# A change to a kernel

A Trainium2 kernel in raw Bass. Each change is traced through the code before it is run; then its result is given, and at the end why.

## The inputs

From the reference program:

~~~python
kernel_name = 'mk_conv_preact_d2_conv_nchw512_r2_ba38c7'
~~~

The reference program's inputs, by name, type and shape:

~~~text
x: float32 [4, 256, 32, 32]
L0_conv_ln_w: float32 [256]
L0_conv_ln_b: float32 [256]
L0_conv_q_w: float32 [256, 256]
L0_conv_k_w: float32 [256, 256]
L0_conv_v_w: float32 [256, 256]
L0_conv_o_w: float32 [256, 256]
L0_conv_W1: float32 [8, 32, 32]
L0_conv_b1: float32 [8, 1, 32]
L0_conv_ttt_ln_w: float32 [8, 32]
L0_conv_ttt_ln_b: float32 [8, 32]
L0_conv_lr_w: float32 [8, 1, 256]
L0_conv_lr_b: float32 [8, 1, 1]
L0_conv_tok_idx_delta: float32 [16]
L0_conv_post_w: float32 [256]
L0_conv_post_b: float32 [256]
L1_conv_W: float32 [256, 281]
L1_conv_bias: float32 [256]
~~~

## The kernel

This version passes the check below. Parts that the changes do not touch are left out, as marked.

~~~python
from contextlib import ExitStack
import numpy as np
import concourse.bass as bass
from concourse import mybir
F32 = mybir.dt.float32
ALU = mybir.AluOpType
ACT = mybir.ActivationFunctionType
AX = mybir.AxisListType
ds = bass.ds
P = 128
B, C, H, W_ = 4, 256, 32, 32
N = H * W_
NT = B * N
J = C // P
NH, HD, CS = 8, 32, 16
NC = N // CS
E = 2
BLK = 512
NBLK = NT // BLK
PER = N // BLK
GROUP = 8
KS = 5
S = KS * KS
PAD = KS // 2
RB = 4
NRB = H // RB
XW = W_ + 2 * PAD
# ... lines 28 to 40 left out
def build(nc, x, out, wq, wk, wv, wo, wlr, wx, ws, params, consts, rope):
    ctx = ExitStack()
    with ctx:
        def sb(name, shape):
            return ctx.enter_context(nc.sbuf_tensor(name, shape, F32))
        def sem(name):
            return ctx.enter_context(nc.semaphore(name))
        X = sb("X", [P, J, NT])
        KP = sb("KP", [P, J, NT])
        QP = sb("QP", [P, J, NT])
        TK = sb("TK", [P, J, 2, NT])
        TT, KN = TK[:, :, 0, :], TK[:, :, 1, :]
# ... lines 53 to 57 left out
        def pcol(name, i=0, n=1, rows=P):
            at = PARAM_AT[name][0] + i
            return par[0:rows, at:at + n]
# ... lines 61 to 65 left out
        gn_a, gn_c = scol(B * J), scol(B * J)
# ... lines 67 to 101 left out
        PS = ctx.enter_context(nc.psum_tensor("PS", [P, 8, BLK], F32))
# ... lines 103 to 105 left out
        pick = sb("pick", [P, 4, P])
        def ccol(name, i=0, n=None, rows=P):
            at, w = CONST_AT[name]
            n = w - i if n is None else n
            return cst[0:rows, at + i:at + i + n]
        ident, mean_c, mean_g = ccol("ident"), ccol("mean_c"), ccol("mean_g")
        def group_norm(block, src, tag, extra_vector=None, extra_loads=None, have_stats=False):
            s_bn, s_mv, s_g1, s_gc, s_dev, s_g2, s_var, s_sd, s_r, s_a = (
                sem(f"{tag}_{n}") for n in ("bn", "mv", "g1", "gc", "dev", "g2", "var", "sd", "r", "a"))
            s_in = [sem(f"{tag}_in{b}") for b in range(B)]
            s_par = sem(f"{tag}_par")
# ... lines 117 to 122 left out
            def _(dve):
                for b in range(0 if have_stats else B):
                    for j in range(J):
                        if extra_loads:
                            dve.wait_ge(s_in[b], 16)
                        for h in range(PER):
                            nc.vector.bn_stats(
                                st[:, b, h, j, :],
                                src[:, j, b * N + h * BLK:b * N + (h + 1) * BLK]).then_inc(s_bn, 1)
# ... lines 132 to 145 left out
                nc.vector.tensor_tensor(gdev, gdev, gdev, ALU.mult).then_inc(s_dev, 1)
                dve.wait_ge(s_g2, 1)
                nc.vector.tensor_tensor(gdev, PS[:, 1, 0:B * J], g2[:, :, 1], ALU.add).then_inc(s_var, 1)
                dve.wait_ge(s_sd, 1)
                nc.vector.reciprocal(gn_a, gn_a).then_inc(s_r, 1)
                dve.wait_ge(s_r, 1)
                nc.vector.scalar_tensor_tensor(gn_c, g2[:, :, 0], -1.0, gn_a, ALU.mult, ALU.mult
# ... lines 153 to 162 left out
            def _(act):
# ... lines 164 to 167 left out
                nc.scalar.activation(gn_a, gdev, ACT.Sqrt, bias=eps5).then_inc(s_sd, 1)
        xv = x.rearrange("b (j p) n -> p j b n", p=P)
        carve = Carve()
        cosT, sinT = carve(N), carve(N)
        sq = carve(J, BLK)
        sd = carve(P)
# ... lines 174 to 179 left out
        s_k0 = sem("s_k0")
        s_pick = sem("pick_rows")
        s_wl0 = sem("wl_zero")
        s_w, s_rt, s_sp2 = sem("s_w"), sem("ropetab"), sem("spread_table")
        FIRST = CONST_AT["spread"][0]
        def first_loads(sp, s_in, s_par):
            sp.dma_start(X[:, :, 0:N], xv[:, :, 0, :]).then_inc(s_in[0], 16)
            sp.dma_start(par[:, :], params).then_inc(s_par, 16)
            sp.dma_start(cst[:, 0:FIRST], consts[:, 0:FIRST]).then_inc(s_par, 16)
            for b in range(1, B):
                sp.dma_start(X[:, :, b * N:(b + 1) * N], xv[:, :, b, :]).then_inc(s_in[b], 16)
# ... lines 191 to 198 left out
        with nc.Block() as block:
            s_d = sem("derive")
            def derive(dve, s_par):
# ... lines 202 to 207 left out
                nc.vector.tensor_scalar(neg_g, pcol("g", 0, E), -1.0, None, ALU.mult).then_inc(s_d, 1)
                nc.vector.tensor_tensor(bbg, pcol("bb", 0, E), pcol("g", 0, E), ALU.mult).then_inc(s_d, 1)
                nc.vector.tensor_tensor(g2row, pcol("g_row", 0, HD), pcol("g_row", 0, HD), ALU.mult
                                        ).then_inc(s_d, 1)
                n[0] = 3
                link(nc.vector.tensor_tensor(tok, ccol("inv_t"), pcol("delta", 0, CS), ALU.add))
                link(nc.vector.tensor_scalar(tok, tok, 0.0, None, ALU.max))
                link(nc.vector.tensor_tensor(
                    amask.rearrange("p (e t) -> p e t", e=E),
                    ccol("causal").rearrange("p (e t) -> p e t", e=E),
                    tok.unsqueeze(1).broadcast_to([P, E, CS]), ALU.mult))
                link(nc.vector.tensor_scalar(amask, amask, -1.0, None, ALU.mult))
                link(nc.vector.tensor_scalar(upd_mask, ccol("emask"), tok[:, CS - 1:CS], -1.0,
                                             ALU.mult, ALU.mult))
                link(nc.vector.tensor_scalar(ones_blk[:, :], ccol("chunk_ones"), tok[:, CS - 1:CS], -1.0,
                                             ALU.mult, ALU.mult))
                w1 = pcol("w1", 0, J * HD).rearrange("p (j d) -> p j d", d=HD)
                link(nc.vector.tensor_reduce(gdev[:, 0:J], w1, AX.X, ALU.add))
                link(nc.vector.tensor_reduce(gdev[:, J:J + 1], pcol("b1_row", 0, HD), AX.X, ALU.add))
                link(nc.vector.scalar_tensor_tensor(
                    w0.rearrange("p (j d) -> p j d", d=HD),
                    gdev[:, 0:J].unsqueeze(2).broadcast_to([P, J, HD]), -1.0 / HD, w1, ALU.mult, ALU.add))
                link(nc.vector.scalar_tensor_tensor(
                    b0, gdev[:, J:J + 1].broadcast_to([P, HD]), -1.0 / HD, pcol("b1_row", 0, HD),
                    ALU.mult, ALU.add))
            @block.gpsimd
            def _(pool):
# ... lines 235 to 238 left out
                pool.memset(pick[:, :, :], 0.0).then_inc(s_pick, 1)
                pool.wait_ge(s_pick, 1)
                for g in range(4):
                    pool.memset(pick[HD * g:HD * g + 1, g, :], 1.0).then_inc(s_pick, 1)
# ... lines 243 to 248 left out
        def layer_norm(tag, src, sq, sd, eps, w, b, scale, spread_bank, ready=None, sums=None, at=None):
            q = {n: sem(f"{tag}_{n}") for n in ("in", "mean", "xc", "sq", "var", "sd", "rs", "wide", "xh", "xn", "add",
                                               "addsq")}
            def tile(i, j):
                return src[:, j, ds((i if at is None else at[i]) * BLK, BLK)]
            def act_a(act, i):
                for j in range(J):
                    scale(act, i, j).then_inc(q["in"], 1)
            def pool_sum(pool, i, first):
                mean, there = value(pool, i + 0), value(pool, i * J + J)
                pool.wait_ge(s_k0, 2)
                pool.wait_ge(q["in"], there)
                if not first:
                    pool.wait_ge(q["mean"], mean)
                nc.gpsimd.tensor_tensor(sums[0], tile(i, 0), tile(i, 1), ALU.add).then_inc(q["add"], 1)
            def pool_sum_squares(pool, i, first):
                var, there = value(pool, i + 0), value(pool, i * J + J)
                pool.wait_ge(s_k0, 2)
                pool.wait_ge(q["sq"], there)
                if not first:
                    pool.wait_ge(q["var"], var)
                nc.gpsimd.tensor_tensor(sums[1], sq[:, 0, :], sq[:, 1, :], ALU.add).then_inc(q["addsq"], 1)
            def pe_mean(pe, i, first):
                if not first:
                    pe.wait_ge(q["xc"], i * J)
                if sums:
                    pe.wait_ge(q["add"], i + 1)
                    nc.tensor.matmul(PS[:, 0, :], mean_c, sums[0], start=True, stop=True
                                     ).then_inc(q["mean"], 1)
                    return
                pe.wait_ge(ready or q["in"], i * J + J)
                for j in range(J):
                    m = nc.tensor.matmul(PS[:, 0, :], mean_c, tile(i, j), start=(j == 0), stop=(j == J - 1))
                m.then_inc(q["mean"], 1)
            def dve_center(dve, i):
                dve.wait_ge(q["mean"], i + 1)
                for j in range(J):
                    nc.vector.tensor_tensor(tile(i, j), tile(i, j), PS[:, 0, :], ALU.subtract
                                            ).then_inc(q["xc"], 1)
            def act_square(act, i, first):
                if not first:
                    act.wait_ge(q["addsq" if sums else "var"], i + 0)
                for j in range(J):
                    act.wait_ge(s_k0, 2)
                    act.wait_ge(q["xc"], i * J + j + 1)
                    nc.scalar.activation(sq[:, j, :], tile(i, j), ACT.Square).then_inc(q["sq"], 1)
            def pe_var(pe, i, first):
                if not first:
                    pe.wait_ge(q["xh"], i * J)
                if sums:
                    pe.wait_ge(q["addsq"], i + 1)
                else:
                    pe.wait_ge(q["sq"], i * J + J)
                parts = (sums[1],) if sums else (sq[:, 0, :], sq[:, 1, :])
                for k, v in enumerate(parts):
                    for g in range(4):
                        m = nc.tensor.matmul(PS[HD * g:HD * g + HD, 1, 0:P], mean_c[:, 0:HD],
                                             v[:, g * P:(g + 1) * P], start=(k == 0),
                                             stop=(k == len(parts) - 1), skip_group_check=True)
                m.then_inc(q["var"], 1)
            def act_sd(act, i, first):
                act.wait_ge(q["var"], i + 1)
                if not first:
                    act.wait_ge(q["wide"], i + 0)
                nc.scalar.activation(sd, PS[:, 1, 0:P], ACT.Sqrt, bias=eps).then_inc(q["sd"], 1)
            def dve_invert(dve, i):
                dve.wait_ge(q["sd"], i + 1)
                nc.vector.reciprocal(sd, sd).then_inc(q["rs"], 1)
            def pe_widen(pe, i, first):
                if first:
                    pe.wait_ge(s_pick, 5)
                pe.wait_ge(q["rs"], i + 1)
                if not first:
                    pe.wait_ge(q["xh"], i * J)
                for g in range(4):
                    m = nc.tensor.matmul(PS[:, spread_bank, g * P:(g + 1) * P], pick[:, g, :], sd,
                                         start=True, stop=True, skip_group_check=True)
                m.then_inc(q["wide"], 1)
            def dve_scale(dve, i):
                dve.wait_ge(q["wide"], i + 1)
                for j in range(J):
                    nc.vector.tensor_tensor(tile(i, j), tile(i, j), PS[:, spread_bank, :], ALU.mult
                                            ).then_inc(q["xh"], 1)
            def act_affine(act, i):
                for j in range(J):
                    act.wait_ge(s_k0, 2)
                    act.wait_ge(q["xh"], i * J + j + 1)
                    nc.scalar.activation(tile(i, j), tile(i, j), ACT.Identity, scale=pcol(w, j),
                                         bias=pcol(b, j)).then_inc(q["xn"], 1)
            return q, tile, act_a, pe_mean, dve_center, act_square, pe_var, act_sd, dve_invert, pe_widen, dve_scale, \
                act_affine, pool_sum, pool_sum_squares
        ga8 = sb("ga8", [P, 2, J, NBLK])
        def spread_gn(dve, s):
            for k, src in enumerate((gn_a, gn_c)):
                for j in range(J):
                    nc.vector.tensor_copy(
                        ga8[:, k, j, :].rearrange("p (b h) -> p b h", h=PER),
                        src.rearrange("p (b j) -> p b j", j=J)[:, :, j].unsqueeze(2).broadcast_to([P, B, PER])
                    ).then_inc(s, 1)
        s_sp, s_qperm = sem("gn_spread"), sem("qperm")
        with nc.Block() as block:
            q1, xt, act_a, pe_mean, dve_center, act_square, pe_var, act_sd, dve_invert, pe_widen, dve_scale, \
                act_affine, pool_sum, pool_sum_squares = \
                layer_norm("ln1", X, sq, sd, eps5, "ln_w", "ln_b",
                           lambda act, i, j: nc.scalar.activation(
                               X[:, j, ds(i * BLK, BLK)], X[:, j, ds(i * BLK, BLK)], ACT.Identity,
                               scale=ga8[:, 0, j, ds(i, 1)], bias=ga8[:, 1, j, ds(i, 1)]),
                           1, sums=(sum_x, sum_sq))
            s_proj, s_kc, s_ksw, s_ksin, s_rope, s_tt, s_lr, s_kperm, s_ttf, s_tr, s_sig, s_spread, s_lrh = (
                sem(n) for n in ("proj", "kc", "ksw", "ksin", "rope", "tt", "lr", "kperm", "ttf", "lr_tr", "sig",
                                 "lr_spread", "lr_h"))
            NPJ = 7
            def rate_rows(i):
                if isinstance(i, int) and i == 0:
                    return lrt[:, 0:P]
                return X[:, 0, ds((i - 1) * BLK, P)]
            @block.sync
            def _(sp):
                def permute(i, first):
                    if not first:
                        sp.wait_ge(s_kperm, i * 128)
                    sp.wait_ge(s_rope, i * 2 * J + J)
                    for k in range(J):
                        for a2 in range(2):
                            for e in range(E):
                                a = 2 * k + a2
                                r = 2 * HD * a2 + HD * e
                                sp.dma_start(KN[HD * a:HD * a + HD, e, ds(i * BLK, BLK)],
                                             KP[r:r + HD, k, ds(i * BLK, BLK)]).then_inc(s_kperm, 16)
                permute(0, True)
                with sp.Fori(1, NBLK) as i:
                    permute(i, False)
                sp.wait_ge(s_kperm, NBLK * 128)
                sp.wait_ge(s_sp2, 16)
            @block.tensor
            def _(pe):
                pe.wait_ge(s_w, 64)
                def proj(i, m, first):
                    if m < 2 * J:
                        lhs = lambda j: wkv[:, j, m * P:(m + 1) * P]
                    else:
                        lhs = lambda j: wvw[:, j, (m - 2 * J) * P:(m - 2 * J + 1) * P]
                    if not first:
                        if m < 2 * J:
                            pe.wait_ge(s_ksw, (i - 1) * (2 * J) + m + 1)
                        else:
                            pe.wait_ge(s_tt, (i - 1) * J + m - 2 * J + 1)
                        if m == 0:
                            pe.wait_ge(s_lr, i + 0)
                    for j in range(J):
                        mm = nc.tensor.matmul(PS[:, 2 + m, :], lhs(j), xt(i, j), start=(j == 0), stop=(j == J - 1))
                    mm.then_inc(s_proj, 1)
                def rates(i):
                    pe.wait_ge(s_ksw, value(pe, i * (2 * J) + 1))
                    for j in range(J):
                        for g in range(4):
                            mm = nc.tensor.matmul(PS[HD * g:HD * g + HD, 2, 0:P], wl[:, j, :],
                                                  xt(i, j)[:, g * P:(g + 1) * P], start=(j == 0),
                                                  stop=(j == J - 1), skip_group_check=True)
# ... lines 408 to 429 left out
                pe.wait_ge(q1["xh"], NBLK * J)
# ... lines 431 to 446 left out
            def _(dve):
                def rope_in(i, m, first):
# ... lines 449 to 453 left out
                    nc.vector.tensor_tensor(kc[:, t, :], PS[:, 2 + m, :], cosT[:, h], ALU.mult).then_inc(s_kc, 1)
                    nc.vector.stream_shuffle(ksw[:, t, :], PS[:, 2 + m, :], swap).then_inc(s_ksw, 1)
                def finish_target(i):
                    dve.wait_ge(s_kperm, i * 128 + 128)
                    for j in range(J):
                        dve.wait_ge(s_tt, i * J + j + 1)
                        nc.vector.scalar_tensor_tensor(TT[:, j, ds(i * BLK, BLK)], KN[:, j, ds(i * BLK, BLK)],
                                                       pcol("g", j), TT[:, j, ds(i * BLK, BLK)],
                                                       ALU.mult, ALU.add).then_inc(s_ttf, 1)
# ... lines 463 to 494 left out
            def _(pool):
                def rope_out(i, m):
# ... lines 497 to 502 left out
                    nc.gpsimd.tensor_tensor(ksw[:, t, :], ksw[:, t, :], sinT[:, h], ALU.mult).then_inc(s_ksin, 1)
                    pool.wait_ge(s_rt, 32)
                    pool.wait_ge(s_ksin, done)
                    nc.gpsimd.tensor_tensor(dst, ksw[:, t, :], kc[:, t, :], ALU.add).then_inc(s_rope, 1)
# ... lines 507 to 524 left out
            def _(act):
                def v_out(i, j):
                    act.wait_ge(s_proj, i * NPJ + 2 * J + j + 2)
                    nc.scalar.activation(TT[:, j, ds(i * BLK, BLK)], PS[:, 2 + 2 * J + j, :], ACT.Identity,
                                         scale=neg_g[:, j:j + 1], bias=bbg[:, j:j + 1]).then_inc(s_tt, 1)
# ... lines 530 to 587 left out
        sq, sd = carve(J, BLK), carve(P)
        spare = KP[:, :, :].rearrange("p j n -> p (j n)")[:, 3 * J * (H + 2 * PAD) * W_:]
        wxt = spare[:, 0:J * C].rearrange("p (j c) -> p j c", j=J)
        wsw = spare[:, J * C:J * C + C]
        s_w2 = sem("w2")
        s_pre, s_wo, s_o, s_oc, s_x1, s_st2 = (sem(n) for n in ("pre", "wo", "o", "oc", "x1", "stats2"))
        ORDER = [i * PER + h for h in range(PER) for i in range(B)]
        s_xr = [sem(f"xr{b}") for b in range(B)]
        def gain(act, i, j):
            return nc.scalar.activation(blk_of(TT[:, j, :], ORDER[i]), blk_of(TT[:, j, :], ORDER[i]), ACT.Identity,
                                        scale=pcol("g", j), bias=pcol("bb", j))
        q2, ot, act_a, pe_mean, dve_center, act_square, pe_var, act_sd, dve_invert, pe_widen, \
            dve_scale, act_affine, _, _ = \
            layer_norm("ln2", TT, sq, sd, eps6, "post_w", "post_b", gain,
                       4, ready=s_pre, at=ORDER)
        with nc.Block() as block:
            names = ("init wcopy bcopy kt2 qt2 qr kr tkh khx base qbase corr s1 am z p sq ss sz zc v sd r ts y yp m u u2 "
                     "yl c w yc gl upd attn zq sqq ssq sdq rq zn zt ot").split()
            q = {n: sem(f"scan_{n}") for n in names}
# ... lines 607 to 623 left out
            def _(pe):
                for k in range(J):
                    nc.tensor.matmul(PS[:, WB + k, 0:B * HD].rearrange("p (b d) -> p b d", b=B), ident,
                                     w0[:, k * HD:(k + 1) * HD].unsqueeze(1).broadcast_to([P, B, HD]),
                                     start=True, stop=True, skip_group_check=True)
                nc.tensor.matmul(PS[:, BB, 0:B * HD].rearrange("p (b d) -> p b d", b=B), ident,
                                 b0.unsqueeze(1).broadcast_to([P, B, HD]), start=True, stop=True,
                                 skip_group_check=True).then_inc(q["init"], 1)
                def base(n, p, ready, state):
# ... lines 633 to 637 left out
                    for b in range(B):
                        for k in range(J):
                            for a2 in range(2):
                                r, a = 2 * HD * a2, 2 * k + a2
                                mm = nc.tensor.matmul(
# ... lines 643 to 645 left out
                                    skip_group_check=True)
                    mm.then_inc(q["base"], 1)
                def grads(width, bank, p, part):
                    for b in range(B):
                        for a in range(4):
                            mm = nc.tensor.matmul(PS[HD * a:HD * a + HD, bank, b * width:b * width + HD],
# ... lines 652 to 654 left out
                                                  start=False, stop=True, skip_group_check=True)
                    return mm
                def update(p):
                    for b in range(B):
                        for a in range(4):
                            k, a2 = divmod(a, 2)
                            nc.tensor.matmul(PS[2 * HD * a2:2 * HD * a2 + 2 * HD, WB + k, b * HD:b * HD + HD],
                                             KHX[p][HD * a:HD * a + HD, b, :, :].rearrange("p e d -> p (e d)"),
                                             GL[p][HD * a:HD * a + HD, b, :],
                                             start=False, stop=True, skip_group_check=True)
                    for a in range(4):
                        rows = slice(HD * a, HD * a + HD)
                        mm = nc.tensor.matmul(PS[rows, BB, 0:B * HD], ones_blk[rows, rows],
                                              GL[p][rows, :, :].rearrange("p b d -> p (b d)"),
                                              start=False, stop=True, skip_group_check=True)
                    mm.then_inc(q["upd"], 1)
                def body(c, p):
# ... lines 672 to 694 left out
                    for b in range(B):
                        for k in range(J):
                            for a2 in range(2):
                                r, a = 2 * HD * a2, 2 * k + a2
                                mm = nc.tensor.matmul(
# ... lines 700 to 702 left out
                                    skip_group_check=True)
# ... lines 704 to 732 left out
            def _(dve):
# ... lines 734 to 740 left out
                def out_rows(c, p):
# ... lines 742 to 744 left out
                    nc.vector.tensor_tensor(ZQ[p], PS[:, QB[p], 0:B * HD].rearrange("p (b d) -> p b d", b=B),
                                            Bs[p], ALU.add).then_inc(q["zq"], 1)
                def out_var(c):
                    dve.wait_ge(q["sqq"], c + 1)
                    nc.vector.tensor_reduce(ssq, SQQ, AX.X, ALU.add).then_inc(q["ssq"], 1)
# ... lines 750 to 757 left out
                def body(c, p):
# ... lines 759 to 764 left out
                    nc.vector.tensor_tensor(Z1, zb, Bs[1 - p] if past(c, 1) else Bs[0], ALU.add
                                            ).then_inc(q["z"], 1)
                    dve.wait_ge(q["z"], c + 1)
                    nc.vector.tensor_tensor(PZ, Z1, g2row.unsqueeze(1).broadcast_to([P, B, HD]), ALU.mult
                                            ).then_inc(q["p"], 1)
                    nc.vector.tensor_reduce(sz, Z1, AX.X, ALU.add).then_inc(q["sz"], 1)
                    dve.wait_ge(q["sq"], c + 1)
                    nc.vector.tensor_reduce(ss, SQ, AX.X, ALU.add).then_inc(q["ss"], 1)
                    dve.wait_ge(q["sz"], c + 1)
                    nc.vector.scalar_tensor_tensor(ZC, bc(sz), -1.0 / HD, Z1, ALU.mult, ALU.add
# ... lines 775 to 779 left out
                    dve.wait_ge(q["sd"], c + 1)
                    dve.wait_ge(q["tkh"], c + 1)
                    nc.vector.tensor_tensor(TS, TKH[p][:, 0, :, :], bc(sd1), ALU.mult).then_inc(q["ts"], 1)
# ... lines 783 to 790 left out
                    nc.vector.tensor_tensor(YY[:, 0, :, :], PZ, TS, ALU.add).then_inc(q["y"], 1)
                    dve.wait_ge(q["y"], c + 1)
                    dve.wait_ge(q["zc"], c + 1)
                    nc.vector.tensor_tensor(YY[:, 1, :, :], YY[:, 0, :, :], ZC, ALU.mult).then_inc(q["yp"], 1)
                    dve.wait_ge(q["yp"], c + 1)
                    nc.vector.tensor_reduce(sums, YY.rearrange("p s b d -> p (s b) d"), AX.X, ALU.add
# ... lines 797 to 799 left out
                    nc.vector.scalar_tensor_tensor(
                        cc.rearrange("p s b -> p (s b)"), sums, -1.0 / HD,
                        lead.rearrange("p s b -> p (s b)"), ALU.mult, ALU.mult).then_inc(q["c"], 1)
                    dve.wait_ge(q["c"], c + 1)
                    nc.vector.tensor_tensor(WX, ZC, bc(cc[:, 1, :]), ALU.mult).then_inc(q["w"], 1)
                    dve.wait_ge(q["yl"], c + 1)
                    nc.vector.tensor_tensor(YC, YL, bc(cc[:, 0, :]), ALU.add).then_inc(q["yc"], 1)
                    dve.wait_ge(q["w"], c + 1)
                    dve.wait_ge(q["yc"], c + 1)
                    nc.vector.tensor_tensor(GL[p], WX, YC, ALU.add).then_inc(q["gl"], 1)
# ... lines 810 to 834 left out
                def statistics(i):
                    for m in range(J):
                        dve.wait_ge(s_x1, i * J + m + 1)
                        nc.vector.bn_stats(
                            stat.rearrange("p (k s) -> p k s", s=6)[:, ORDER[i] * J + m, :],
                            blk_of(KN[:, m, :], ORDER[i])).then_inc(s_st2, 1)
# ... lines 841 to 853 left out
            def _(pool):
                def blocks(c, p):
                    if past(c, 2):
                        pool.wait_ge(q["base"], c - 1)
                    nc.gpsimd.tensor_tensor(
                        KT2[p], chunk(KP, c).unsqueeze(2).broadcast_to([P, J * B, E, CS]),
                        ccol("emask_k").unsqueeze(1).unsqueeze(3).broadcast_to([P, J * B, E, CS]),
                        ALU.mult).then_inc(q["kt2"], 1)
# ... lines 862 to 866 left out
                def masks(c, p):
# ... lines 868 to 870 left out
                    nc.gpsimd.tensor_tensor(
                        AM[p].rearrange("p b s e t -> p (b s) e t"),
                        S1[p].unsqueeze(2).broadcast_to([P, 2 * B, E, CS]),
                        mask2.rearrange("p (k e t) -> p k e t", e=E, t=CS), ALU.mult).then_inc(q["am"], 1)
                def out_norm(c, p):
                    if past(c, 1):
                        pool.wait_ge(q["zt"], c + 0)
                    nc.gpsimd.tensor_tensor(ZN, ZQ[p], bc(sdq[1 - p]), ALU.mult).then_inc(q["zn"], 1)
                def body(c, p):
# ... lines 880 to 883 left out
                    nc.gpsimd.tensor_tensor(lead[:, 0, :], var1[p], lrh[:, ds(c, 1), :].squeeze(1), ALU.mult
                                            ).then_inc(q["u"], 1)
                    pool.wait_ge(q["u"], c + 1)
                    nc.gpsimd.tensor_tensor(lead[:, 1, :], var1[p], lead[:, 0, :], ALU.mult).then_inc(q["u2"], 1)
                    pool.wait_ge(q["y"], c + 1)
                    nc.gpsimd.tensor_tensor(YL, YY[:, 0, :, :], bc(lead[:, 0, :]), ALU.mult).then_inc(q["yl"], 1)
# ... lines 890 to 902 left out
                def pre(i):
                    for j in range(J):
                        pool.wait_ge(q2["in"], i * J + j + 1)
                        pool.wait_ge(s_qperm, 16 * 2 * J * E)
                        nc.gpsimd.tensor_tensor(blk_of(TT[:, j, :], ORDER[i]), blk_of(TT[:, j, :], ORDER[i]),
                                                blk_of(X[:, j, :], ORDER[i]), ALU.add).then_inc(s_pre, 1)
                def residual(i):
                    pool.wait_ge(s_xr[ORDER[i] // PER], 16)
                    for m in range(J):
                        pool.wait_ge(s_oc, i * J + m + 1)
                        nc.gpsimd.tensor_tensor(blk_of(KN[:, m, :], ORDER[i]), blk_of(X[:, m, :], ORDER[i]),
                                                blk_of(KN[:, m, :], ORDER[i]), ALU.add).then_inc(s_x1, 1)
# ... lines 915 to 929 left out
            def _(act):
# ... lines 931 to 938 left out
                def khx(c, p):
                    act.wait_ge(q["tkh"], c + 1)
                    for e in range(E):
                        kx = nc.scalar.activation(KHX[p][:, :, e, :], TKH[p][:, 1, :, :], ACT.Copy,
                                                  scale=upd_mask[:, e:e + 1])
# ... lines 944 to 949 left out
                def qt2(c, p):
                    if past(c, 2):
                        act.wait_ge(q["qbase"], c - 1)
                    for e in range(E):
                        a = nc.scalar.activation(QT2[p][:, :, e, :], chunk(QP, c), ACT.Copy,
                                                 scale=ccol("emask_k", e, 1))
# ... lines 956 to 965 left out
                def out_sd(c, p):
# ... lines 967 to 969 left out
                    nc.scalar.activation(sdq[1 - p], ssq, ACT.Sqrt, bias=eps6, scale=1.0 / HD).then_inc(q["sdq"], 1)
# ... lines 971 to 975 left out
                def body(c, p):
# ... lines 977 to 979 left out
                    nc.scalar.activation(sd1, ss, ACT.Sqrt, bias=eps6, scale=1.0 / HD).then_inc(q["sd"], 1)
                    if past(c, 1):
                        act.wait_ge(q["u2"], c + 0)
                    nc.scalar.activation(var1[p], ss, ACT.Identity, bias=eps6, scale=1.0 / HD).then_inc(q["v"], 1)
# ... lines 984 to 1029 left out
                act_square(act, 0, True)
                out_store(NC - 4)
                out_sd(NC - 2, 0)
                out_square(NC - 1, 1)
                out_store(NC - 3)
                out_sd(NC - 1, 1)
                act_sd(act, 0, True)
                out_store(NC - 2)
                act_square(act, 1, False)
                act_affine(act, 0)
                out_store(NC - 1)
                act.wait_ge(q["ot"], NC)
                for i in range(NBLK):
                    follow(i)
                output(NBLK - 1)
            @block.sync
            def _(sp):
                for k in range(J):
                    for a2 in range(2):
                        for e in range(E):
                            a = 2 * k + a2
                            r = 2 * HD * a2 + HD * e
                            sp.dma_start(X[HD * a:HD * a + HD, e, :], QP[r:r + HD, k, :]).then_inc(s_qperm, 16)
                sp.dma_start(wsm[:, :, :], wo).then_inc(s_wo, 16)
                sp.wait_ge(s_qperm, 16 * 2 * J * E)
                sp.wait_ge(q["tkh"], NC)
                for b in range(B):
                    sp.dma_start(KN[:, :, b * N:(b + 1) * N], xv[:, :, b, :]).then_inc(s_xr[b], 16)
                sp.wait_ge(q["qbase"], NC)
                sp.dma_start(wxt, wx).then_inc(s_w2, 16)
                sp.dma_start(wsw[0:S, :], ws).then_inc(s_w2, 16)
        with nc.Block() as block:
            group_norm(block, KN, "gn2", have_stats=True)
        flat = lambda t: t[:, :, :].rearrange("p j n -> p (j n)")
        NXP = J * XW * W_
        XP = [flat(KP)[:, s * NXP:(s + 1) * NXP].rearrange("p (j r x) -> p j r x", j=J, x=W_)
              for s in range(3)]
        NG = NRB * KS * XW
        GW = KS * W_
        G = flat(QP)[:, 0:NG]
        STAGES = [(NRB * KS, XW, 16, 20), (NRB * KS, 20, 8, 12), (NRB * KS, 12, 4, 8),
                  (NRB * KS, 8, 2, 6), (NRB * KS, 6, 1, KS)]
        FIRST_BIT = 2
        carve = Carve()
        DST, SRC = [], [G.rearrange("p (r w) -> p r w", w=XW)]
        at = [flat(QP), NG]
        for k, (r, w, _, kept) in enumerate(STAGES):
            n = r * kept
            if at[1] + n > J * NT:
                at = [TT[:, 0, :], 0]
            DST.append(at[0][:, at[1]:at[1] + n].rearrange("p (r w) -> p r w", w=kept))
            if k + 1 < len(STAGES):
                SRC.append(at[0][:, at[1]:at[1] + n].rearrange("p (r w) -> p r w", w=STAGES[k + 1][1]))
            at[1] += n
        TMP = [flat(X)[:, k * 2048:k * 2048 + r * kept].rearrange("p (r w) -> p r w", w=kept)
               for k, (r, w, _, kept) in zip((0, 1, 2, 0, 1), STAGES)]
        YB = [TT[:, 1, s * 2048:(s + 1) * 2048].rearrange("p (k n) -> p k n", k=PER * J)
              for s in range(2)]
        DN = carve(NRB, S)
        DSQ = carve(NRB, S)
        nrm = carve(NRB)
        DT = carve(N)
        ov = out.rearrange("b (j p) n -> p j b n", p=P)
        with nc.Block() as block:
            (s_pad, s_xg, s_gram, s_gs, s_tmp, s_st, s_dsq, s_dss, s_dsd, s_dr, s_dn, s_dt, s_dtc,
             s_conv, s_relu, s_y) = (
                sem(n) for n in ("pad", "xg", "gram", "gs", "btmp", "bstage", "dsq", "dss", "dsd", "dr",
                                 "dn", "dt", "dtc", "conv", "relu", "yfin"))
            s_out = [sem(f"out{s}") for s in range(2)]
            s_ylast = sem("ylast")
            NS = len(STAGES)
            CV = PER * J
            CB = (2, 3, 6, 7)
            @block.sync
            def _(sp):
                def store(b, p, h):
                    if b == B - 1 and h == PER - 1:
                        sp.wait_ge(s_ylast, 1)
                        sp.wait_ge(s_y, b * CV + (h + 1) * J - 1)
                    else:
                        sp.wait_ge(s_y, b * CV + (h + 1) * J)
                    for o in range(J):
                        sp.dma_start(ov[:, o, ds(b, 1), h * BLK:(h + 1) * BLK].rearrange("p b n -> p (b n)"),
                                     YB[p][:, h * J + o, :]).then_inc(s_out[p], 16)
                for b in range(B):
                    for h in range(PER):
                        store(b, b % 2, h)
                for p in range(2):
                    sp.wait_ge(s_out[p], 16 * CV * B // 2)
            @block.gpsimd
            def _(pool):
                for p in range(3):
                    nc.gpsimd.memset(XP[p][:, :, 0:PAD, :], 0.0)
                    nc.gpsimd.memset(XP[p][:, :, XW - PAD:XW, :], 0.0)
                g3 = G.rearrange("p (r x) -> p r x", x=XW)
                nc.gpsimd.memset(g3[:, :, 0:PAD], 0.0)
                nc.gpsimd.memset(g3[:, :, XW - PAD:XW], 0.0).then_inc(s_pad, 1)
                def fin(b, p, k):
                    h, o = divmod(k, J)
                    pool.wait_ge(s_relu, b * CV + k + 1)
                    nc.gpsimd.tensor_tensor(YB[p][:, k, :], YB[p][:, k, :],
                                            KN[:, o, ds(b * N + h * BLK, BLK)], ALU.add).then_inc(s_y, 1)
                for b in range(B):
                    for k in range(CV - (b == B - 1)):
                        fin(b, b % 2, k)
            @block.tensor
            def _(pe):
                pe.wait_ge(s_w2, 32)
                pe.wait_ge(s_pad, 1)
                def gram(b):
                    pe.wait_ge(s_xg, b * J + J)
                    for g in range(NRB // 2):
                        if b or g >= 2:
                            pe.wait_ge(s_gs, b * (NRB // 2) + g - 1)
                        for rb in (2 * g, 2 * g + 1):
                            for j in range(J):
                                for r in range(RB):
                                    row = RB * rb + r
                                    mm = nc.tensor.matmul(
                                        PS[W_ * r:W_ * r + W_, g % 2, (rb % 2) * GW:(rb % 2 + 1) * GW],
                                        XP[b % 3][:, j, PAD + row, :],
                                        XP[b % 3][:, j, row:row + KS, :].rearrange("p r x -> p (r x)"),
                                        start=(j == 0), stop=(j == J - 1), skip_group_check=True)
                        mm.then_inc(s_gram, 1)
                def conv(b, k):
                    h, o = divmod(k, J)
                    if b:
                        pe.wait_ge(s_relu, (b - 1) * CV + k + 1)
                    for j in range(J):
                        nc.tensor.matmul(PS[:, CB[k], :], wxt[:, j, o * P:(o + 1) * P],
                                         XP[b % 3][:, j, PAD + 16 * h:PAD + 16 * h + 16, :].rearrange(
                                             "p r x -> p (r x)"), start=(j == 0), stop=False)
                def turn(b):
                    pe.wait_ge(s_dn, b + 1)
                    if b:
                        pe.wait_ge(s_dtc, b * 2)
                    for rb in range(NRB):
                        tr = nc.tensor.transpose(PS[0:S, 4 + rb // 4, (rb % 4) * P:(rb % 4 + 1) * P],
                                                 DN[:, rb, :], ident)
                        if rb % 4 == 3:
                            tr.then_inc(s_dt, 1)
                def described(b, k):
                    h, o = divmod(k, J)
                    pe.wait_ge(s_dtc, b * 2 + h + 1)
                    nc.tensor.matmul(PS[:, CB[k], :], wsw[0:S, o * P:(o + 1) * P],
                                     DT[0:S, h * BLK:(h + 1) * BLK], start=False, stop=True
                                     ).then_inc(s_conv, 1)
                gram(0)
                for b in range(B):
                    if b + 1 < B:
                        gram(b + 1)
                    conv(b, 0)
                    conv(b, 1)
                    turn(b)
                    conv(b, 2)
                    described(b, 0)
                    described(b, 1)
                    conv(b, 3)
                    described(b, 2)
                    described(b, 3)
            @block.vector
            def _(dve):
                def body(b, first):
                    for k, (r, w, sh, kept) in enumerate(STAGES):
                        if k == 0:
                            dve.wait_ge(s_gs, b * (NRB // 2) + NRB // 2)
                        else:
                            dve.wait_ge(s_st, b * NS + k)
                        nc.vector.tensor_scalar(TMP[k], SRC[k][:, :, sh:sh + kept], ccol("shift_on", FIRST_BIT + k, 1), None,
                                                ALU.mult).then_inc(s_tmp, 1)
                        dve.wait_ge(s_tmp, b * NS + k + 1)
                        nc.vector.scalar_tensor_tensor(DST[k], SRC[k][:, :, 0:kept], ccol("shift_off", FIRST_BIT + k, 1),
                                                       TMP[k], ALU.mult, ALU.add).then_inc(s_st, 1)
                    dve.wait_ge(s_st, b * NS + NS)
                    D = DST[-1].rearrange("p (a r) w -> p a (r w)", r=KS)
                    nc.vector.tensor_tensor(DSQ, D, D, ALU.mult).then_inc(s_dsq, 1)
                    dve.wait_ge(s_dsq, b + 1)
                    nc.vector.tensor_reduce(nrm, DSQ, AX.X, ALU.add).then_inc(s_dss, 1)
                    dve.wait_ge(s_dsd, b + 1)
                    nc.vector.reciprocal(nrm, nrm).then_inc(s_dr, 1)
                    dve.wait_ge(s_dr, b + 1)
                    if not first:
# ... lines 1212 to 1217 stand in the diff
                k = CV - 1
                dve.wait_ge(s_relu, B * CV)
                nc.vector.tensor_tensor(YB[1][:, k, :], YB[1][:, k, :], KN[:, J - 1, NT - BLK:NT], ALU.add
# ... lines 1221 to 1230 stand in the diff
                            bias=gn_c[:, b * J + j:b * J + j + 1]).then_inc(s_xg, 1)
                def evacuate(b):
                    if b:
                        act.wait_ge(s_st, (b - 1) * NS + 1)
                    for g in range(NRB // 2):
                        act.wait_ge(s_gram, b * (NRB // 2) + g + 1)
                        nc.scalar.activation(
                            G.rearrange("p (a r x) -> p a r x", a=NRB, x=XW)[:, 2 * g:2 * g + 2, :, PAD:PAD + W_]
                            .rearrange("p a r x -> p (a r) x"),
                            PS[:, g % 2, 0:2 * GW].rearrange("p (r x) -> p r x", x=W_), ACT.Copy
                        ).then_inc(s_gs, 1)
                def norm(b):
                    act.wait_ge(s_dss, b + 1)
                    nc.scalar.activation(nrm, nrm, ACT.Sqrt, bias=eps6).then_inc(s_dsd, 1)
                def descriptor(b):
                    if b:
                        act.wait_ge(s_conv, b * CV)
                    for h in range(2):
                        act.wait_ge(s_dt, b * 2 + h + 1)
                        nc.scalar.activation(DT[0:S, h * BLK:(h + 1) * BLK], PS[0:S, 4 + h, :], ACT.Copy
                                             ).then_inc(s_dtc, 1)
                def relu(b):
                    p = b % 2
                    if b >= 2:
                        act.wait_ge(s_out[p], (b // 2) * 16 * CV)
                    for k in range(CV):
                        h, o = divmod(k, J)
# ... lines 1258 to 1264 stand in the diff
                for b in range(B):
                    if b + 1 < B:
                        evacuate(b + 1)
                    norm(b)
                    if 3 <= b + 2 < B:
                        scale(b + 2)
                    descriptor(b)
                    relu(b)
def constants():
    p = np.arange(P)
    row_e, row_t = (p // CS) % E, p % CS
    c = {}
    c["ident"] = np.eye(P)
    c["mean_c"] = np.full((P, P), 1.0 / C)
    c["mean_g"] = (p[:, None] // GROUP == p[None, :] // GROUP) / GROUP
    c["chunk_ones"] = p[:, None] // CS == p[None, :] // CS
    c["emask"] = row_e[:, None] == np.arange(E)
    c["emask_k"] = ((p // HD) % E)[:, None] == np.arange(E)
    col_e, col_t = np.divmod(np.arange(E * CS), CS)
    c["causal"] = (row_e[:, None] == col_e) & (row_t[:, None] <= col_t)
    c["inv_t"] = np.broadcast_to((1.0 / np.arange(1, CS + 1, dtype=np.float32)), (P, CS))
    r, xx = np.divmod(p, W_)
    bits = np.stack([(r >> 1) & 1, r & 1] + [(xx >> k) & 1 for k in (4, 3, 2, 1, 0)], 1)
    c["shift_on"], c["shift_off"] = bits, 1 - bits
    c["spread"] = np.concatenate([(p[:, None] == n * CS + col_t[None, :]) * (col_e == e) / HD
                                  for n in range(8) for e in range(E)], 1)
    table = np.concatenate([np.asarray(c[k], np.float32).reshape(P, w) for k, w in CONST.items()], 1)
    inv = (1.0 / 10000.0 ** (np.arange(0, HD, 2, dtype=np.float32) / np.float32(HD))).astype(np.float32)
    angle = np.arange(N, dtype=np.float32)[None, :] * inv[:, None]
    cos, sin = np.cos(angle), np.sin(angle)
    rope = np.stack([np.tile(np.concatenate([cos, cos]), (P // HD, 1)),
                     np.tile(np.concatenate([-sin, sin]), (P // HD, 1))], 1)
    return np.ascontiguousarray(table), np.ascontiguousarray(rope.astype(np.float32))
def kernel(x, L0_conv_ln_w, L0_conv_ln_b, L0_conv_q_w, L0_conv_k_w, L0_conv_v_w, L0_conv_o_w, L0_conv_W1,
           L0_conv_b1, L0_conv_ttt_ln_w, L0_conv_ttt_ln_b, L0_conv_lr_w, L0_conv_lr_b,
           L0_conv_tok_idx_delta, L0_conv_post_w, L0_conv_post_b, L1_conv_W, L1_conv_bias):
    import concourse.bacc as bacc
    from concourse.bass_utils import run_bass_kernel_spmd
    a = np.asarray
    paired = [4 * e + 2 * k + a2 for k in range(J) for a2 in range(2) for e in range(E)]
    rows = [4 * e + g for g in range(4) for e in range(E)]
    def stationary(w):
        return np.ascontiguousarray(a(w).T.reshape(J, P, -1).transpose(1, 0, 2))
    def by_head(w):
        return a(w).reshape(NH, HD, C)[paired].reshape(C, C)
    def channels(v):
        return a(v).reshape(J, P).T
    pars = dict(
        ln_w=channels(L0_conv_ln_w), ln_b=channels(L0_conv_ln_b), post_w=channels(L0_conv_post_w),
        post_b=channels(L0_conv_post_b), conv_b=channels(L1_conv_bias),
        g=channels(a(L0_conv_ttt_ln_w).reshape(C)), bb=channels(a(L0_conv_ttt_ln_b).reshape(C)),
        g_row=np.repeat(a(L0_conv_ttt_ln_w)[rows], CS, 0),
        b1_row=np.repeat(a(L0_conv_b1).reshape(NH, HD)[rows], CS, 0),
        delta=np.tile(a(L0_conv_tok_idx_delta)[None], (P, 1)),
        lr_b=np.tile(a(L0_conv_lr_b).reshape(NH, 1), (P // NH, 1)),
        w1=a(L0_conv_W1)[paired].reshape(J, P, HD).transpose(1, 0, 2).reshape(P, J * HD),
    )
    table, rope = constants()
    arrays = dict(
        x=np.ascontiguousarray(a(x).reshape(B, C, N)),
        wq=stationary(by_head(L0_conv_q_w)), wk=stationary(by_head(L0_conv_k_w)),
        wv=stationary(L0_conv_v_w), wo=stationary(L0_conv_o_w),
        wlr=stationary(a(L0_conv_lr_w).reshape(NH, C)),
        wx=stationary(a(L1_conv_W)[:, :C]), ws=np.ascontiguousarray(a(L1_conv_W)[:, C:].T),
        params=np.ascontiguousarray(np.concatenate([pars[k] for k in PARAM], 1)),
        consts=table, rope=rope)
    nc = bacc.Bacc("TRN2", target_bir_lowering=False, num_devices=1)
    order = ["x", "wq", "wk", "wv", "wo", "wlr", "wx", "ws", "params", "consts", "rope"]
    aps = {k: nc.dram_tensor(f"in_{k}", arrays[k].shape, F32, kind="ExternalInput").ap() for k in order}
    o = nc.dram_tensor("out_0", (B, C, N), F32, kind="ExternalOutput").ap()
# ... lines 1335 to 1337 left out
    return r.results[0]["out_0"].reshape(B, C, H, W_)
~~~

## The check

Each version is built for the chip and then run in the instruction-level simulator with its race detector on. The run must end, and the outputs must be finite and agree with the reference within bounds. A version can fail by a data race, a semaphore race, a deadlock, NaN or inf, wrong values, a read of memory that it has not written, or a refusal by the build. The simulator fills memory that was never written with NaN and refuses most reads of bytes that still belong to an earlier tile. The race detector takes semaphore waits and drains, with what follows from them, as order. Queue order serves between TensorE's matmuls and transposes, except in the row-tile case below; on another engine it does not order a compute instruction's write after an earlier compute instruction's read, whatever the distance. It also counts as data races, when nothing orders them, two engines on one PSUM bank and 32-partition quadrant, reads included; two matmuls from different row tiles of one tiling mode into one bank and quadrant; and two Pool instructions in which different Q7 cores both read or both write the same 16 partitions, the cores being counted from each operand's start partition. A wait on an engine's compute instruction covers its earlier compute instructions. Most reads of SBUF or PSUM bytes last written under another tensor's name are refused, padding included.

## Change 1, to the kernel above

~~~diff
--- before.py
+++ after.py
@@ -1212,6 +1212,9 @@
                         dve.wait_ge(s_dt, b * 2)
                     nc.vector.tensor_tensor(DN, D, nrm.unsqueeze(2).broadcast_to([P, NRB, S]), ALU.mult
                                             ).then_inc(s_dn, 1)
+                j = J - 1
+                nc.vector.tensor_scalar(XP[0][:, j, PAD:PAD + H, :].rearrange("p r x -> p (r x)"), KN[:, j, 0:N],
+                                        gn_a[:, j:j + 1], gn_c[:, j:j + 1], ALU.mult, ALU.add).then_inc(s_xg, 1)
                 body(0, True)
                 with dve.Fori(1, B) as b:
                     body(b, False)
@@ -1221,10 +1224,10 @@
                                         ).then_inc(s_ylast, 1)
             @block.scalar
             def _(act):
-                def scale(b):
+                def scale(b, n=J):
                     if b >= 3:
                         act.wait_ge(s_conv, (b - 2) * CV)
-                    for j in range(J):
+                    for j in range(n):
                         nc.scalar.activation(
                             XP[b % 3][:, j, PAD:PAD + H, :].rearrange("p r x -> p (r x)"),
                             KN[:, j, b * N:(b + 1) * N], ACT.Identity, scale=gn_a[:, b * J + j:b * J + j + 1],
@@ -1258,7 +1261,7 @@
                         act.wait_ge(s_conv, b * CV + k + 1)
                         nc.scalar.activation(YB[p][:, k, :], PS[:, CB[k], :], ACT.Relu,
                                              bias=pcol("conv_b", o)).then_inc(s_relu, 1)
-                scale(0)
+                scale(0, 1)
                 scale(1)
                 evacuate(0)
                 scale(2)
~~~

### Trace

1. The diff in order.
 - Hunk 1: before `body(0, True)`, VectorE gains a `tensor_scalar` that writes `XP[0][:, 1, PAD:PAD+H, :]` from `KN[:, 1, 0:N]` with scalars `gn_a[:, 1:2]` and `gn_c[:, 1:2]`, and increments `s_xg` by 1.
 - Hunk 2: ScalarE's `scale` takes `n=J` and loops `for j in range(n)`.
 - Hunk 3: `scale(0)` becomes `scale(0, 1)`, so ScalarE writes only j=0 of image 0.
 - No PSUM bank or shape of a buffer changes.

2. Are the new operands legal and equal to the old ones? The ScalarE form is Identity(scale*x + bias) with column `b * J + j`, which for b=0, j=1 is column 1. The new line takes columns 1 of `gn_a` and `gn_c`, with mult then add. Output and input are both [128, 1024] fp32 in SBUF: 32 rows of 32 columns flatten to 1024. The two pointer scalars share fp32, as the Trainium skill's page on DVE scalar operands asks. The values agree.

3. Are the sources ready, and is the destination free? `gn_a`, `gn_c` and `KN` were produced in earlier Blocks, and the replaced ScalarE line read the same bytes at the same Block start without a wait. The DVE now reads them in that same Block, so the Block boundary serves it too. XP[0] occupies `flat(KP)[0:NXP]`. Pool memsets rows 0:PAD and XW-PAD:XW, that is 0:2 and 34:36; the new write covers rows 2:34, so they are disjoint. `wxt` and `wsw` lie past three XP images in KP (offset 3*J*36*32 = 3*NXP). TMP lives in X, and DST in QP and TT, so the following `body(0)` does not touch XP.

4. Is the later reuse of XP[0] covered? `scale(3)` waits `s_conv >= (3 - 2) * CV = 4`. Those four increments come from `described(0, k)` on TensorE, behind conv(0) and gram(0) in its queue. So if TensorE ran after the new write, reuse is ordered. That leaves the question of what makes TensorE run after it.

5. Count `s_xg` by hand. Before the change ScalarE alone incremented it: scale(0) gives 1, 2; scale(1) gives 3, 4; scale(2) gives 5, 6. The wait `s_xg >= b * J + J` then named exact instructions. Now ScalarE gives A1 (image 0, j=0), A2, A3 (image 1), A4, A5 (image 2), and VectorE gives one V1 at any time.

6. gram(0) waits for 2. The pairs that can meet it are {A1, V1} and {A1, A2}. Does any line hold A2 back until V1? `scale(1)` has b=1, below 3, so its `s_conv` wait is absent; no ScalarE line waits on VectorE before scale(1) issues. `evacuate(0)` comes after it. V1 has no preceding wait either. The two engines are independent, so 2 can be reached by A1 and A2 with V1 still running.

7. What follows in that case? gram(0) loops both j and reads `XP[0][:, 1, ...]`, which would be partly unwritten by the new instruction. On the usual timing, VectorE handles 1024 fp32 elements in a 2-port mode in about 600 ns, and ScalarE needs about 1 us for A1, so {A1, V1} would usually meet the wait and the values would be right. The wait is nonetheless ambiguous between V1 and A2, and A2 is not ordered against the wait.

8. Other waits on the same semaphore: gram(1) waits for 4. The available increments are A1, A2, A3, V1 and also A4 from scale(2). ScalarE has `evacuate(0)` between scale(1) and scale(2), and that waits for `s_gram` from gram(0), but gram(0) may itself have passed without V1. Thus A4 can also stand in for V1 in principle. gram(2) waits for 6, with the same dependence. No line elsewhere waits directly on V1; `s_dn` covers it only after VectorE reaches body(0)'s end, later than gram(0).

9. Deadlock question: the total stays J per image, 2*B in all, so every threshold is reached. gram(0)'s wait on `s_xg` needs no more than scale(0, 1) and either V1 or A2. `body(0)` waits for `s_gs` after V1 has issued. No cycle arises.

10. Weighing: operands, placement and totals hold. The fault is the shared `s_xg`, where two unordered engines increment and gram(0)'s threshold 2 can be met by different sets. This ambiguity exists on every schedule. The unordered read of XP[0] j=1 is its consequence. The forecast is a semaphore race reported first, with a data race on XP[0] as the alternative.

Verdict before the run: it fails with a semaphore race (chance of passing: 5 in 100).

### Result

The version failed with a semaphore race.

~~~text
SemaphoreRace: PE (I-8735) waits for semaphore $232 xg >= 2, which can be met by Activation (I-9214) (incremented it to 1), DVE (I-9125) (incremented it to 2) and also by Activation (I-9214) (incremented it to 1), Activation (I-9215) (incremented it to 3), Activation (I-9216) (incremented it to 4): on hardware the wait may pass after either.
~~~

## Trying a fix

Steps 5 and 6 found it: on `xg`, I-9214 is A1, I-9125 is V1, I-9215 and I-9216 are A2 and A3. V1 needs a DVE-only count. `s_ylast` is one already, which saves a semaphore; `s_xg` thresholds drop by one.

~~~diff
--- before.py
+++ after.py
@@ -1105,5 +1105,5 @@
                 def store(b, p, h):
                     if b == B - 1 and h == PER - 1:
-                        sp.wait_ge(s_ylast, 1)
+                        sp.wait_ge(s_ylast, 2)
                         sp.wait_ge(s_y, b * CV + (h + 1) * J - 1)
                     else:
@@ -1138,5 +1138,7 @@
                 pe.wait_ge(s_pad, 1)
                 def gram(b):
-                    pe.wait_ge(s_xg, b * J + J)
+                    if b == 0:
+                        pe.wait_ge(s_ylast, 1)
+                    pe.wait_ge(s_xg, b * J + J - 1)
                     for g in range(NRB // 2):
                         if b or g >= 2:
@@ -1215,5 +1217,5 @@
                 j = J - 1
                 nc.vector.tensor_scalar(XP[0][:, j, PAD:PAD + H, :].rearrange("p r x -> p (r x)"), KN[:, j, 0:N],
-                                        gn_a[:, j:j + 1], gn_c[:, j:j + 1], ALU.mult, ALU.add).then_inc(s_xg, 1)
+                                        gn_a[:, j:j + 1], gn_c[:, j:j + 1], ALU.mult, ALU.add).then_inc(s_ylast, 1)
                 body(0, True)
                 with dve.Fori(1, B) as b:
~~~

ScalarE alone now raises `s_xg`: 1 after image 0, then 3, 5 and 7, exactly what `gram` waits for. V1 raises `s_ylast` to 1 for `gram(0)`; the final VectorE add raises it to 2 for the last store. That add waits for every `s_relu`, so it follows `gram(0)`. The new risk is the store's threshold, moved to 2 accordingly. Reuse of `XP[0]` stays behind `gram(0)` through `s_conv`. No cycle appears, so a pass is likely. Chance of passing: 93 in 100.

The patched version passed the check.

The run confirms that the waits and totals hold in the simulator; the patched version was not run on a chip. The patch cures the fault. VectorE still writes the j=1 half, and only `gram(0)` waits for it, which it needs since it reads that half. Nothing of the change is given up. `s_ylast` now carries two meanings, so a further VectorE increment on it would need a recount.

## Why change 1 failed

The rule, from the settled points on waits: an increment that a wait for at least a count did not count is safe when it is ordered after the wait or after the increments that the wait counted; here every increment is 1 and can stand in for another, and A2 had neither order. Before the change, ScalarE's queue gave that order for every increment of `s_xg`.

A chip would be exposed: the Trainium skill's overview says engines synchronize only through semaphores. If VectorE is late, `gram(0)` reads the j=1 half before it is written. That schedule was not run.

The trace in hindsight. The forecast was right, and by the right cause. Steps 5 and 6 decided it by counting `s_xg` per engine and finding no line that holds the first increment of `scale(1)` behind VectorE.

Step 8 is false for image 2: "gram(2) waits for 6, with the same dependence". Before `scale(3)`, ScalarE can supply only 1 + 2 + 2 = 5. Its sixth comes from `scale(3)`, which waits for `s_conv` at 4. That needs `turn(0)` and so `s_dn`, which VectorE raises after its new write. Six therefore includes VectorE's increment.

Step 3 is also false where it puts `DST` in `QP` and `TT`. `G` takes 1440 elements of `flat(QP)`, and the five stages take 800, 480, 320, 240 and 200 more. That ends at 3480, below `J * NT` = 8192, so every `DST` lies in `QP`. Its conclusion holds: `body(0)` does not touch `XP`.

The result settles that the checker reports the ambiguity even when VectorE's increment arrived second. The unordered read of `XP[0]` was not reported; in the patched version `gram(0)`'s wait for `s_ylast` at 1 orders it. The store's wait for 2 still names the final add, because both increments come from VectorE and the add comes last.

To carry over. When part of a job moves to a second engine but keeps its semaphore, list for each wait which sets of increments can reach the threshold, including the first engine's next increments. If an increment that a wait does not count is ordered neither after that wait nor after the increments that it counts, add that order, or count the moved part on a semaphore whose increments are ordered, such as one that only its own engine's compute instructions raise. After moving a count, recount every old threshold on both semaphores.
